# A change to a kernel

A Trainium2 kernel in Tile. Each change is traced through the code before it is run; then its result is given, and at the end why.

## The inputs

The reference program's inputs, by name, type and shape:

~~~text
L0_attn_x: float32 [4, 512, 128]
L0_attn_ln_g: float32 [128]
L0_attn_ln_b: float32 [128]
L0_attn_mh_g: float32 [8, 64]
L0_attn_mh_b: float32 [8, 64]
L0_attn_W_up_l: float32 [256, 128]
L0_attn_b_up_l: float32 [256]
L0_attn_W_up_r: float32 [512, 128]
L0_attn_b_up_r: float32 [512]
L0_attn_W_down: float32 [128, 512]
L0_attn_b_down: float32 [128]
L0_attn_conv_w: float32 [4]
L0_attn_conv_b: float32 []
L0_attn_W_skip: float32 [512, 256]
L0_attn_b_skip: float32 [512]
L0_attn_W_i: float32 [8, 256]
L0_attn_b_i: float32 [8]
L0_attn_W_f: float32 [8, 256]
L0_attn_b_f: float32 [8]
L0_attn_W_o: float32 [512, 256]
L0_attn_b_o: float32 [512]
L0_attn_W_q: float32 [512, 256]
L0_attn_b_q: float32 [512]
L0_attn_W_k: float32 [512, 256]
L0_attn_b_k: float32 [512]
L0_attn_W_v: float32 [512, 256]
L0_attn_b_v: float32 [512]
L0_ffn_w_router: float32 [128, 8]
L0_ffn_w1: float32 [8, 128, 512]
L0_ffn_b1: float32 [8, 512]
L0_ffn_w2: float32 [8, 512, 128]
L0_ffn_b2: float32 [8, 128]
~~~

## The kernel

This version passes the check below.

~~~python
from contextlib import ExitStack
import concourse.bass as bass
import concourse.tile as tile
from concourse import mybir
from concourse._compat import with_exitstack
F32 = mybir.dt.float32
F32R = mybir.dt.float32r
BF16 = mybir.dt.bfloat16
I32 = mybir.dt.int32
AF = mybir.ActivationFunctionType
ALU = mybir.AluOpType
AX = mybir.AxisListType
B, S, D = 4, 512, 128
P = 128
NT = S // P
E, F = 8, 512
NF = F // P
H, HD = 8, 64
HID = H * HD
NC = HID // P
UP = 2 * D
NU = UP // P
K = 4
CAP = 15.0
EPS_LN, EPS_IN = 1e-5, 1e-6
MAGIC = 0x5F3759DF
C_B1, C_B2, C_BUPL, C_BSH = 0, 32, 40, 42
C_BUPR, C_BQ, C_BK, C_BSKIP, C_MHG, C_MHB = 50, 54, 58, 62, 66, 70
C_LNG, C_LNB, C_N = 74, 75, 76
R_BV, R_BO, R_BD, R_CW, R_CB, R_N = 0, 512, 1024, 1152, 1156, 1157
W_Q, W_K, W_SKIP, W_V, W_O, W_N = 0, 512, 1024, 1536, 2048, 2560
K_ID, K_U, K_REV, K_TOK = 0, P, 2 * P, 2 * P + E
K_WR, K_COL = 2 * P + E + 16, 2 * P + 2 * E + 16
A_C, A_R, A_V, A_O, A_N = 0, 256, 768, 1280, 1792
X_Q, X_K, X_SKIP, X_G, X_N = 0, 512, 1024, 1536, 1576
GF = 32
G_ROW, G_LEN, G_BIG = 64, 3, 256.0
BANKS = {"mm": 2, "at": 2, "nm": 2, "fm": 2}
BUFS = {
    "wa": 4, "w12": 2, "hT": 10, "yea": 2, "stg": 6, "xl": 4, "xe": 2, "xTa": 2, "yg": 4,
    "hf": 4, "hh": 5, "hl": 5, "w": 4, "k": 2, "q": 2, "qt": 2, "u": 2, "kt": 2, "r": 2,
    "xn": 2, "xc": 2, "dh": 4, "an": 2, "kw": 2, "dn": 2, "st": 2, "hsm": 2, "hv": 2, "hy": 2,
    "ha": 2, "hna": 2, "hnb": 2, "rst": 2, "rmv": 2, "rna": 2, "rnb": 2,
}
GROUPS = {"a": (4, 128), "b": (12, 320)}
@with_exitstack
def kernel_body(ctx, tc, t, out):
    nc = tc.nc
    V, A, G, PE = nc.vector, nc.scalar, nc.gpsimd, nc.tensor
    const = ctx.enter_context(tc.tile_pool(name="const", bufs=1))
    wk = ctx.enter_context(tc.tile_pool(name="wk", bufs=1))
    ps = ctx.enter_context(tc.tile_pool(name="ps", bufs=1, space=bass.MemoryType.PSUM))
    count = [0]
    def nm(s):
        count[0] += 1
        return f"{s}_{count[0]}"
    def psum(shape, tag):
        return ps.tile(shape, F32, tag=tag, name=nm("p" + tag), bufs=BANKS[tag])
    def sb(shape, tag, dtype=F32):
        return wk.tile(shape, dtype, tag=tag, name=nm(tag), bufs=BUFS.get(tag, 1))
    sizes = {
        F32: B * NT * D + K_COL + C_N + P + P + 8 + 4 * (3 * NT + NT * E // 2) + NC * D + R_N + 2 + 2 * NT * 2 * (HD + 1) + 2 + 4 * NC,
        F32R: 2 * A_N + 2 * NU * X_N + H * P + NC * P + S,
    }
    stretch = {d: const.tile([P, n], d, name=f"held{k}") for k, (d, n) in enumerate(sizes.items())}
    used = dict.fromkeys(sizes, 0)
    def held(shape, name, dtype=F32):
        n = 1
        for k in shape[1:]:
            n *= k
        c = used[dtype]
        used[dtype] += n
        assert used[dtype] <= sizes[dtype]
        d = stretch[dtype][0 : shape[0], c : c + n]
        if len(shape) == 3:
            d = d.rearrange("p (a b) -> p a b", a=shape[1])
        return d
    def load(name, shape, src):
        d = held(shape, name)
        nc.sync.dma_start(out=d, in_=src)
        return d
    def f32(ap):
        return ap.bitcast(F32)
    xs = [held([P, NT, D], f"x{b}") for b in range(B)]
    def load_x(b):
        nc.sync.dma_start(out=xs[b], in_=t["x"][b].rearrange("(i p) d -> p i d", p=P))
    load_x(0)
    kst = held([P, K_COL + C_N], "kst")
    nc.sync.dma_start(out=kst, in_=t["kst"])
    ident = kst[:, K_ID : K_ID + P]
    wr = kst[:, K_WR : K_WR + E]
    col = kst[:, K_COL : K_COL + C_N]
    rev = kst[:, K_REV : K_REV + E]
    tok = {"a": kst[:, K_TOK : K_TOK + 4], "b": kst[:, K_TOK + 4 : K_TOK + 16]}
    zero = sb([P, 512], "zero")
    G.memset(zero, 0.0)
    ones = held([P, P], "ones")
    G.memset(ones, 1.0)
    ustr = held([P, P // 2], "ustr").bitcast(BF16)
    V.tensor_copy(ustr, kst[:, K_U : K_U + P])
    onesb = held([P, P // 2], "onesb").bitcast(BF16)
    V.tensor_copy(onesb, ones)
    over = held([P, 8], "over")
    n_over = [0]
    scr, ysc = {}, {}
    for g, (n, C) in GROUPS.items():
        scr[g] = tc.dram_tile([E * C + n * P, D], F32, name=f"scr_{g}")
        ysc[g] = tc.dram_tile([E * C, D], F32, name=f"ysc_{g}")
    before = {g: [] for g in GROUPS}
    def raw(ins):
        return getattr(ins, "ins", ins)
    def after(ins, other):
        tc.add_manual_dep(
            ins, other.name,
            mybir.DependencyInfo(mybir.DependencyClass.Sync, mybir.DependencyReason.DATA),
            reason="rows of a mixture",
        )
    def clear(g):
        for r in range(0, E * GROUPS[g][1], 512):
            ins = nc.sync.dma_start(
                out=scr[g][r : r + 512].rearrange("(p q) d -> p (q d)", p=P), in_=zero
            )
            before[g].append(raw(ins))
    def gather(R, tile, rows, n):
        ins = raw(nc.sync.dma_start(
            out=tile, in_=scr[R["g"]][rows : rows + n * P].rearrange("(e p) d -> p e d", p=P)
        ))
        if not R["read"]:
            before[R["g"]] = []
        R["read"].append(ins)
        before[R["g"]].append(ins)
        for other in R["mine"]:
            after(ins, other)
        return ins
    clear("a")
    def rsqrt(y, v, shape, tag):
        a, b = sb(shape, tag + "na"), sb(shape, tag + "nb")
        V.tensor_scalar(y.bitcast(I32), v.bitcast(I32), 1, None, ALU.logical_shift_right)
        V.tensor_scalar(y.bitcast(I32), y.bitcast(I32), -1, MAGIC, ALU.mult, ALU.add)
        for _ in range(3):
            V.tensor_tensor(a, y, y, ALU.mult)
            V.scalar_tensor_tensor(b, a, -0.5, v, ALU.mult, ALU.mult)
            V.scalar_tensor_tensor(y, b, 1.5, y, ALU.add, ALU.mult)
    def product(p, terms):
        n = len(terms) * 3
        k = 0
        for lh, ll, rh, rl in terms:
            for l, r in ((lh, rh), (lh, rl), (ll, rh)):
                PE.matmul(p, l, r, start=(k == 0), stop=(k == n - 1))
                k += 1
    def split(h, l, w, eng=None):
        A.copy(h, w)
        (eng or G).tensor_tensor(l, w, f32(h), ALU.subtract)
    def choose(lg, n, wgt, oh):
        wide = [P, n, E]
        lgs, eq = sb(wide, "clg"), sb(wide, "ceq")
        mx, sm = sb([P, n, 1], "cmx"), sb([P, n, 1], "csm")
        fi = sb([P, n, 1], "cfi")
        V.tensor_copy(lgs, lg)
        V.tensor_reduce(mx, lgs, AX.X, ALU.max)
        V.tensor_tensor(eq, lgs, mx.to_broadcast(wide), ALU.is_equal)
        V.tensor_tensor(eq, eq, rev.unsqueeze(1).to_broadcast(wide), ALU.mult)
        V.tensor_reduce(fi, eq, AX.X, ALU.max)
        V.tensor_tensor(oh, eq, fi.to_broadcast(wide), ALU.is_equal)
        V.tensor_tensor(lgs, lgs, mx.to_broadcast(wide), ALU.subtract)
        A.activation(lgs, lgs, AF.Exp)
        V.tensor_reduce(sm, lgs, AX.X, ALU.add)
        V.tensor_scalar(sm, sm, 2.0, None, ALU.mult)
        V.reciprocal(wgt, sm)
        return fi
    chosen = {
        g: held([P, n * E // 2], f"oh{g}").bitcast(BF16).rearrange("p (n e) -> p n e", e=E)
        for g, (n, _) in GROUPS.items()
    }
    spots = {
        f"{g}{k}": [held([P, NT], f"{x}{g}{k}") for x in ("si", "gi", "wgt")]
        for g, (n, _) in GROUPS.items() for k in range(n // NT)
    }
    def group(g):
        return {"g": g, "mine": [], "read": [], "seqs": []}
    def route(b, R, tag="fm"):
        g, k = R["g"], len(R["seqs"])
        C = GROUPS[g][1]
        n, id_ = NT, f"{g}{k}"
        st, mv = sb([P, n, 6], "rst"), sb([P, n, 2], "rmv")
        xl = sb([P, n, D], "xl")
        x = xs[b]
        for j in range(n):
            V.bn_stats(st[:, j, :], x[:, j, :])
            V.bn_aggr(mv[:, j, :], st[:, j, :])
        va, rs = sb([P, n], "rva"), sb([P, n], "rrs")
        V.tensor_scalar(va, mv[:, :, 1], EPS_LN, None, ALU.add)
        rsqrt(rs, va, [P, n], "r")
        for j in range(n):
            V.tensor_scalar(
                xl[:, j, :], x[:, j, :], mv[:, j, 0:1], rs[:, j : j + 1],
                ALU.subtract, ALU.mult,
            )
        yield
        tp = psum([P, n, P], tag)
        for j in range(n):
            PE.transpose(tp[:, j, :], xl[:, j, :], ident)
        xT = sb([P, n, P], "rxT")
        A.copy(xT, tp)
        lg = psum([P, n, E], tag)
        for j in range(n):
            PE.matmul(lg[:, j, :], xT[:, j, :], wr, start=True, stop=True)
        oh = chosen[g]
        now = oh[:, k * n : (k + 1) * n, :]
        si, gi, wgt = spots[id_]
        si, gi, wgt = si.bitcast(I32), gi.bitcast(I32), wgt.unsqueeze(2)
        fi = choose(lg, n, wgt, now)
        yield
        wide = [P, n, E]
        t8, rk = sb(wide, "rt8"), sb([P, n, 1], "rrk")
        rp = psum(wide, tag)
        PE.matmul(rp, ustr, now, start=True, stop=False, skip_group_check=True)
        for j in range((k + 1) * n - 1):
            i = max(0, j + 1 - k * n)
            PE.matmul(
                rp[:, i:, :], onesb, oh[:, j : j + 1, :].to_broadcast([P, n - i, E]),
                start=False, stop=(i == n - 1), skip_group_check=True,
            )
        V.tensor_tensor(t8, rp, now, ALU.mult)
        V.tensor_reduce(rk, t8, AX.X, ALU.add)
        ec, pg = sb([P, n, 1], "rec"), sb([P, 1], "rpg")
        d, pos = sb([P, n, 1], "rd"), sb([P, n, 1], "rpos")
        V.tensor_scalar(ec, fi, -float(C), float(E * C), ALU.mult, ALU.add)
        V.tensor_tensor(pos, ec, rk, ALU.add)
        V.tensor_tensor(d, tok[g][:, k * n : (k + 1) * n].unsqueeze(2), pos, ALU.subtract)
        V.scalar_tensor_tensor(d, rk, float(C), d, ALU.is_ge, ALU.mult)
        V.tensor_tensor(si.unsqueeze(2), pos, d, ALU.add)
        V.scalar_tensor_tensor(gi.unsqueeze(2), rk, float(C - 1), ec, ALU.min, ALU.add)
        o = n_over[0]
        n_over[0] += 1
        V.tensor_reduce(pg, rk.rearrange("p n o -> p (n o)"), AX.X, ALU.max)
        V.tensor_scalar(over[:, o : o + 1], pg, float(C), None, ALU.is_ge)
        R["seqs"].append((b, si, gi, wgt, xl))
    def scatter(R, k, js=range(NT)):
        _, si, _, _, xl = R["seqs"][k]
        for j in js:
            ins = G.indirect_dma_start(
                out=scr[R["g"]],
                out_offset=bass.IndirectOffsetOnAxis(ap=si[:, j : j + 1], axis=0),
                in_=xl[:, j, :], in_offset=None,
            )
            ins = raw(ins)
            for other in R["mine"]:
                tc.declare_no_dep(ins, other, reason="distinct rows")
            for other in before[R["g"]]:
                after(ins, other)
            R["mine"].append(ins)
    def w_of(e, tile):
        nc.sync.dma_start(out=tile, in_=t["w12"][e])
        return tile[:, 0:F], tile[:, F:].rearrange("p (c d) -> p c d", d=D)
    def bias1(e, c):
        return col[:, C_B1 + e * NF + c : C_B1 + e * NF + c + 1]
    def fetch_a(then=None):
        ws = []
        for e in range(E):
            if e == E // 2 and then is not None:
                then()
            ws.append(w_of(e, sb([P, 2 * F], "wa")))
        return ws
    def experts_a(R, tags, ws, then=None):
        g, C = "a", GROUPS["a"][1]
        turn = [0]
        def bank(shape):
            turn[0] += 1
            return psum(shape, tags[turn[0] % len(tags)])
        b2 = sb([P, E, D], "b2")
        xes = []
        for e0 in range(0, E, 4):
            xe = sb([P, 4, D], "xe")
            xes.append(xe)
            ins = gather(R, xe, e0 * C, 4)
        with tc.issue_after(ins):
            nc.sync.dma_start(out=b2, in_=t["b2"].partition_broadcast(P))
            if then is not None:
                then()
        for e0 in range(0, E, 4):
            xe = xes[e0 // 4]
            tp = bank([P, 4, P])
            for k in range(4):
                PE.transpose(tp[:, k, :], xe[:, k, :], ident)
            xT = sb([P, 4, P], "xTa")
            A.copy(xT, tp)
            ye = sb([P, 4, D], "yea")
            yp = bank([P, 4, D])
            for k in range(4):
                e = e0 + k
                w1e, w2e = ws[e]
                hT = [sb([P, C], "hT") for c in range(NF)]
                hp = bank([P, NF, C])
                for c in range(NF):
                    PE.matmul(
                        hp[:, c, :], w1e[:, c * P : (c + 1) * P], xT[:, k, :],
                        start=True, stop=True,
                    )
                for c in range(NF):
                    if c < 2:
                        A.activation(hT[c], hp[:, c, :], AF.Relu, bias=bias1(e, c))
                    else:
                        V.tensor_scalar(hT[c], hp[:, c, :], bias1(e, c), 0.0, ALU.add, ALU.max)
                for c in range(NF):
                    PE.matmul(
                        yp[:, k, :], hT[c], w2e[:, c, :], start=(c == 0), stop=(c == NF - 1)
                    )
            V.tensor_tensor(ye, yp, b2[:, e0 : e0 + 4, :], ALU.add)
            nc.scalar.dma_start(
                out=ysc[g][e0 * C : (e0 + 4) * C].rearrange("(e p) d -> p e d", p=P), in_=ye
            )
    def experts_b(R):
        g, C = "b", GROUPS["b"][1]
        n = 2 * C // P
        parts = ((0, 3), (3, n))
        xT, yT, hs = {}, {}, {}
        def enter(q):
            xe = sb([P, n, D], "xe")
            gather(R, xe, 2 * q * C, n)
            xh, xl = sb([P, 2 * C], "xTh", F32R), sb([P, 2 * C], "xTl", F32R)
            for s0, s1 in parts:
                tp = psum([P, s1 - s0, P], "fm")
                for s in range(s0, s1):
                    PE.transpose(tp[:, s - s0, :], xe[:, s, :], ident)
                f = slice(s0 * P, s1 * P)
                tpf = tp.rearrange("p s t -> p (s t)")
                A.copy(xh[:, f], tpf)
                V.tensor_tensor(xl[:, f], tpf, f32(xh[:, f]), ALU.subtract)
            xT[q] = xh, xl
            yT[q] = sb([P, 2 * C], "yT")
        def first(e):
            q, k = divmod(e, 2)
            f = slice(k * C, (k + 1) * C)
            xh, xl = xT[q]
            w = sb([P, 2 * F], "w12")
            nc.sync.dma_start(out=w, in_=t["w12"][e])
            w1h, w1l = sb([P, F], "w1h", F32R), sb([P, F], "w1l", F32R)
            w2h, w2l = sb([P, F], "w2h", F32R), sb([P, F], "w2l", F32R)
            split(w1h, w1l, w[:, 0:F])
            split(w2h, w2l, w[:, F:], V)
            hs[e] = []
            for c in range(NF):
                cc = slice(c * P, (c + 1) * P)
                hp = psum([P, C], "fm")
                product(hp, [(w1h[:, cc], w1l[:, cc], xh[:, f], xl[:, f])])
                hf = sb([P, C], "hf")
                A.activation(hf, hp, AF.Relu, bias=bias1(e, c))
                hh, hl = sb([P, C], "hh", F32R), sb([P, C], "hl", F32R)
                V.tensor_copy(hh, hf)
                (V, G)[c % 2].tensor_tensor(hl, hf, f32(hh), ALU.subtract)
                hs[e].append((w2h[:, cc], w2l[:, cc], hh, hl))
        def second(e):
            q, k = divmod(e, 2)
            yp = psum([P, C], "fm")
            product(yp, hs[e])
            A.activation(
                yT[q][:, k * C : (k + 1) * C], yp, AF.Identity,
                bias=col[:, C_B2 + e : C_B2 + e + 1],
            )
        def leave(q):
            rows = slice(2 * q * C, 2 * (q + 1) * C)
            ye = sb([P, n, D], "ye")
            for s0, s1 in parts:
                tp = psum([P, s1 - s0, P], "fm")
                for s in range(s0, s1):
                    PE.transpose(tp[:, s - s0, :], yT[q][:, s * P : (s + 1) * P], ident)
                V.tensor_copy(ye[:, s0:s1, :], tp)
            nc.sync.dma_start(out=ysc[g][rows].rearrange("(s p) d -> p s d", p=P), in_=ye)
        enter(0)
        first(0)
        for e in range(E):
            if e + 1 < E:
                if (e + 1) % 2 == 0:
                    enter((e + 1) // 2)
                first(e + 1)
            second(e)
            if e % 2 == 1:
                leave(e // 2)
    def combine(R, k, js=range(NT), store=False):
        b, _, gi, wgt, _ = R["seqs"][k]
        for j in js:
            x = xs[b][:, j, :]
            yg = sb([P, D], "yg")
            G.indirect_dma_start(
                out=yg, out_offset=None, in_=ysc[R["g"]],
                in_offset=bass.IndirectOffsetOnAxis(ap=gi[:, j : j + 1], axis=0),
            )
            V.scalar_tensor_tensor(x, yg, wgt[:, j, :], x, ALU.mult, ALU.add)
            if store:
                nc.sync.dma_start(out=out[b, j * P : (j + 1) * P], in_=x)
    wah, wal = held([P, A_N], "wah", F32R), held([P, A_N], "wal", F32R)
    wxh, wxl = held([P, NU, X_N], "wxh", F32R), held([P, NU, X_N], "wxl", F32R)
    wd = held([P, NC, D], "wd")
    row = held([P, R_N], "row")
    selc, psel = held([P, H, P], "selc", F32R), held([P, NC, P], "psel", F32R)
    pst = held([P, S], "pst", F32R)
    bgate = held([H, 2], "bgate")
    cst = [held([P, NT, 2 * (HD + 1)], f"cst{k}") for k in range(2)]
    hb = held([P, 2 + NC], "hb")
    bk8 = held([P, NC], "bk8")
    bsk = held([P, NC], "bsk")
    mg8 = held([P, NC], "mg8")
    staged = {}
    def load_weights():
        nc.sync.dma_start(out=row, in_=t["rows"].partition_broadcast(P))
        def fetch(name, src, n=512):
            staged[name] = sb([P, n], "stg")
            nc.sync.dma_start(out=staged[name], in_=src)
        staged["up"] = sb([P, K - 1 + 2 * UP], "up")
        nc.sync.dma_start(out=staged["up"], in_=t["w_up"])
        fetch("right", t["w_up_r"])
        for w0 in (W_V, W_O):
            for u in range(NU):
                fetch((w0, u), t["w_proj"][u, :, w0 : w0 + HID])
        fetch("gate", t["w_gate"], NU * (X_N - X_G))
        nc.sync.dma_start(out=bgate, in_=t["gbias"])
        for q in range(4):
            fetch(q, t["sels"][:, q * 512 : (q + 1) * 512])
        for w0 in (W_K, W_Q, W_SKIP):
            for u in range(NU):
                fetch((w0, u), t["w_proj"][u, :, w0 : w0 + HID])
        nc.sync.dma_start(out=wd, in_=t["w_down"].rearrange("p (c d) -> p c d", d=D))
    def derive_weights():
        V.tensor_scalar(bgate, bgate, 1.0 / CAP, None, ALU.mult)
        for k in range(2):
            G.memset(cst[k], 0.0)
            G.memset(cst[k][0:HD, 0, HD : HD + 1], 1.0)
            G.memset(cst[k][HD:P, 0, 2 * HD + 1 : 2 * HD + 2], 1.0)
        lng, lnb = col[:, C_LNG : C_LNG + 1], col[:, C_LNB : C_LNB + 1]
        wul = staged["up"][:, 0 : K - 1 + UP]
        nat = staged["up"][:, K - 1 + UP :].rearrange("p (u d) -> p u d", d=D)
        wc = sb([P, UP], "wc")
        bsh = col[:, C_BSH : C_BSH + NU * K].rearrange("p (u k) -> p u k", k=K)
        bc = sb([P, NU], "bc")
        for m in range(K):
            tap = row[:, R_CW + m : R_CW + m + 1]
            if m == 0:
                V.tensor_scalar(wc, wul[:, 0:UP], tap, None, ALU.mult)
                V.tensor_scalar(
                    bc, bsh[:, :, 0], tap, row[:, R_CB : R_CB + 1], ALU.mult, ALU.add
                )
            else:
                V.scalar_tensor_tensor(wc, wul[:, m : m + UP], tap, wc, ALU.mult, ALU.add)
                V.scalar_tensor_tensor(bc, bsh[:, :, m], tap, bc, ALU.mult, ALU.add)
        wur = staged["right"]
        bp = psum([P, NU + NC + NU, 1], "mm")
        for u in range(NU):
            PE.matmul(bp[:, u, :], wc[:, u * P : (u + 1) * P], lnb, start=True, stop=True)
        for c in range(NC):
            PE.matmul(
                bp[:, NU + c, :], wur[:, c * P : (c + 1) * P], lnb, start=True, stop=True
            )
        for u in range(NU):
            PE.matmul(
                bp[:, NU + NC + u, :], wul[:, K - 1 + u * P : K - 1 + (u + 1) * P], lnb,
                start=True, stop=True,
            )
        bl = sb([P, NU], "bl")
        V.tensor_tensor(hb[:, 0:NU], bp[:, 0:NU, 0], bc, ALU.add)
        V.tensor_tensor(
            hb[:, NU:], bp[:, NU : NU + NC, 0], col[:, C_BUPR : C_BUPR + NC], ALU.add
        )
        V.tensor_tensor(bl, bp[:, NU + NC :, 0], col[:, C_BUPL : C_BUPL + NU], ALU.add)
        V.tensor_scalar(bk8, col[:, C_BK : C_BK + NC], HD ** -0.5, None, ALU.mult)
        V.tensor_scalar(mg8, col[:, C_MHG : C_MHG + NC], HD ** 0.5, None, ALU.mult)
        V.tensor_tensor(
            bsk, col[:, C_BSKIP : C_BSKIP + NC], col[:, C_MHB : C_MHB + NC], ALU.add
        )
        V.tensor_scalar(wc, wc, lng, None, ALU.mult)
        split(wah[:, A_C : A_C + UP], wal[:, A_C : A_C + UP], wc)
        V.tensor_scalar(wur, wur, lng, None, ALU.mult)
        split(wah[:, A_R : A_R + HID], wal[:, A_R : A_R + HID], wur, V)
        bb = sb([P, NU, P], "bb")
        for u in range(NU):
            V.tensor_scalar(bb[:, u, :], ones, bl[:, u : u + 1], None, ALU.mult)
        for a0, w0, r0 in ((A_V, W_V, R_BV), (A_O, W_O, R_BO)):
            ws = [staged[w0, u] for u in range(NU)]
            pp, pb = psum([P, HID], "mm"), psum([P, HID], "mm")
            for u in range(NU):
                PE.matmul(pp, nat[:, u, :], ws[u], start=(u == 0), stop=(u == NU - 1))
            for u in range(NU):
                PE.matmul(pb, bb[:, u, :], ws[u], start=(u == 0), stop=(u == NU - 1))
            V.tensor_tensor(row[:, r0 : r0 + HID], pb, row[:, r0 : r0 + HID], ALU.add)
            w = sb([P, HID], "wf")
            A.activation(w, pp, AF.Copy, scale=lng)
            split(wah[:, a0 : a0 + HID], wal[:, a0 : a0 + HID], w)
        split(
            wxh[:, :, X_G:X_N], wxl[:, :, X_G:X_N],
            staged["gate"].rearrange("p (u c) -> p u c", u=NU),
        )
        for q, dst in enumerate((selc[:, 0:4, :], selc[:, 4:8, :], psel, pst)):
            V.tensor_copy(dst if q == 3 else dst.rearrange("p h t -> p (h t)"), staged[q])
        for x0, w0 in ((X_K, W_K), (X_Q, W_Q), (X_SKIP, W_SKIP)):
            for u in range(NU):
                w = staged[w0, u]
                if w0 == W_K:
                    V.tensor_scalar(w, w, HD ** -0.5, None, ALU.mult)
                split(
                    wxh[:, u, x0 : x0 + HID], wxl[:, u, x0 : x0 + HID], w, (G, V)[u]
                )
    seqs = [dict() for _ in range(B)]
    pairs = [dict() for _ in range(B * NC)]
    def norm(s):
        q, x = seqs[s], xs[s]
        st, mv = sb([P, NT, 6], "lst"), sb([P, NT, 2], "lmv")
        for i in range(NT):
            V.bn_stats(st[:, i, :], x[:, i, :])
            V.bn_aggr(mv[:, i, :], st[:, i, :])
        va, rs = sb([P, 2, NT], "lva"), sb([P, 2, NT], "lrs")
        V.tensor_scalar(va[:, 0, :], mv[:, :, 1], EPS_LN, None, ALU.add)
        V.tensor_scalar(
            va[:, 1, :], mv[:, :, 1], 1.0 + EPS_IN, EPS_LN * EPS_IN, ALU.mult, ALU.add
        )
        rsqrt(rs, va, [P, 2, NT], "l")
        xn = sb([P, NT, D], "xn")
        for i in range(NT):
            V.tensor_scalar(
                xn[:, i, :], x[:, i, :], mv[:, i, 0:1], rs[:, 1, i : i + 1],
                ALU.subtract, ALU.mult,
            )
        sc, bi = sb([P, NT, 1], "lsc"), sb([P, NT, 1], "lbi")
        V.scalar_tensor_tensor(
            bi, mv[:, :, 0:1], -1.0, rs[:, 0, :].unsqueeze(2), ALU.mult, ALU.mult
        )
        V.tensor_scalar(sc, rs[:, 0, :].unsqueeze(2), 1.0, None, ALU.add)
        for i in range(NT):
            A.activation(
                x[:, i, :], x[:, i, :], AF.Identity, bias=bi[:, i, :], scale=sc[:, i, :]
            )
        G.tensor_tensor(
            x, x, row[:, R_BD : R_BD + D].unsqueeze(1).to_broadcast([P, NT, D]), ALU.add
        )
        tp = psum([P, NT, P], "mm")
        for i in range(NT):
            PE.transpose(tp[:, i, :], xn[:, i, :], ident)
        q["nh"], q["nl"] = sb([P, S], "xnh", F32R), sb([P, S], "xnl", F32R)
        tpf = tp.rearrange("p i t -> p (i t)")
        A.copy(q["nh"], tpf)
        V.tensor_tensor(q["nl"], tpf, f32(q["nh"]), ALU.subtract)
    def conv(s):
        q = seqs[s]
        q["ch"], q["cl"] = sb([P, NU, S], "xch", F32R), sb([P, NU, S], "xcl", F32R)
        for u in range(NU):
            p = psum([P, S], "mm")
            w = slice(A_C + u * P, A_C + (u + 1) * P)
            product(p, [(wah[:, w], wal[:, w], q["nh"], q["nl"])])
            xc = sb([P, S], "xc")
            A.activation(xc, p, AF.Silu, bias=hb[:, u : u + 1])
            V.tensor_copy(q["ch"][:, u, :], xc)
            V.tensor_tensor(q["cl"][:, u, :], xc, f32(q["ch"][:, u, :]), ALU.subtract)
    def from_conv(p, q, c0, n):
        product(
            p,
            [
                (wxh[:, u, c0 : c0 + n], wxl[:, u, c0 : c0 + n], q["ch"][:, u, :], q["cl"][:, u, :])
                for u in range(NU)
            ],
        )
    def gates(s):
        q = seqs[s]
        p = psum([GF + H, S], "mm")
        from_conv(p, q, X_G, X_N - X_G)
        gi, gf, gs = sb([H, S], "gi"), sb([H, S], "gf"), sb([H, S], "gs")
        R = sb([H, NT, 1], "gR")
        A.activation(gi, p[0:H, :], AF.Tanh, bias=bgate[:, 0:1], scale=1.0 / CAP)
        A.activation(gf, p[GF : GF + H, :], AF.Tanh, bias=bgate[:, 1:2], scale=1.0 / CAP)
        V.tensor_tensor_scan(
            gs, ones[0:H, 0:1].to_broadcast([H, S]), gf, 0.0, ALU.mult, ALU.add
        )
        V.tensor_tensor(gi, gi, gs, ALU.subtract)
        V.tensor_tensor_scan(gf, gi, gi, 0.0, ALU.max, ALU.max)
        G.memset(R[:, 0, :], 0.0)
        V.tensor_copy(
            R[:, 1:NT, :], gf.rearrange("h (i t) -> h i t", t=P)[:, 0 : NT - 1, P - 1 : P]
        )
        gi3, gf3 = (g.rearrange("h (i t) -> h i t", t=P) for g in (gi, gf))
        gs3 = gs.rearrange("h (i t) -> h i t", t=P)
        V.tensor_tensor(gs3, R.to_broadcast([H, NT, P]), gf3, ALU.subtract)
        g2 = gf3[:, 0:3, :]
        V.tensor_tensor(
            g2, gi3[:, 0:3, :], R[:, 1:NT, :].to_broadcast([H, 3, P]), ALU.subtract
        )
        V.tensor_tensor(gi3, gi3, R.to_broadcast([H, NT, P]), ALU.subtract)
        m = pst
        V.tensor_copy(m[0:H, :], gs)
        V.tensor_tensor(m[GF : GF + H, :], gs, f32(m[0:H, :]), ALU.subtract)
        gt = psum([P, 7, H], "at")
        for i in range(NT):
            PE.transpose(gt[:, i, :], gi3[:, i, :], ident[0:H, 0:H])
        for i in range(3):
            PE.transpose(gt[:, NT + i, :], g2[:, i, :], ident[0:H, 0:H])
        q["an"], q["kw"] = sb([P, NT, H], "an"), sb([P, 3, H], "kw")
        A.activation(q["an"], gt[:, 0:NT, :], AF.Copy, scale=CAP)
        A.activation(q["kw"], gt[:, NT:, :], AF.Exp, scale=CAP)
    def values(s):
        q = seqs[s]
        q["va"] = sb([P, NT, H, HD + 1], "va")
        G.memset(q["va"][:, :, :, HD : HD + 1], 1.0)
        for i in range(NT):
            p = psum([P, HID], ("nm", "mm")[i % 2])
            r = slice(i * P, (i + 1) * P)
            w = slice(A_V, A_V + HID)
            product(p, [(q["nh"][:, r], q["nl"][:, r], wah[:, w], wal[:, w])])
            V.tensor_tensor(
                q["va"][:, i, :, 0:HD],
                p.rearrange("p (h d) -> p h d", d=HD),
                row[:, R_BV : R_BV + HID].rearrange("p (h d) -> p h d", d=HD),
                ALU.add,
            )
    def outgate(s):
        q = seqs[s]
        q["th"] = sb([P, NT, HID], "th")
        for i in range(NT):
            p = psum([P, HID], ("at", "mm")[i % 2])
            r = slice(i * P, (i + 1) * P)
            w = slice(A_O, A_O + HID)
            product(p, [(q["nh"][:, r], q["nl"][:, r], wah[:, w], wal[:, w])])
            V.tensor_tensor(q["th"][:, i, :], p, row[:, R_BO : R_BO + HID], ALU.add)
            A.activation(q["th"][:, i, :], q["th"][:, i, :], AF.Tanh, scale=0.5)
    turn = [0]
    def bank(j):
        turn[0] += 1
        return "fm" if 4 <= j < 11 and turn[0] % 2 else "at"
    def keys(j):
        s, c = divmod(j, NC)
        q, h = seqs[s], pairs[j]
        p = psum([P, S], "mm")
        from_conv(p, q, X_K + c * P, P)
        h["k"] = sb([P, S], "k")
        A.activation(h["k"], p, AF.Identity, bias=bk8[:, c : c + 1])
    def queries(j):
        s, c = divmod(j, NC)
        q, h = seqs[s], pairs[j]
        p = psum([P, S], "mm")
        from_conv(p, q, X_Q + c * P, P)
        h["q"] = sb([P, S], "q")
        A.activation(h["q"], p, AF.Identity, bias=col[:, C_BQ + c : C_BQ + c + 1])
    def decays(j):
        s, c = divmod(j, NC)
        q, h = seqs[s], pairs[j]
        h["w"] = []
        for k in range(2):
            p = psum([P, NT, P], bank(j))
            PE.matmul(
                p.rearrange("p i t -> p (i t)"), selc[:, 2 * c + k, :], pst, start=True, stop=True
            )
            w = sb([P, NT, P], "w")
            for i in range(NT):
                A.activation(
                    w[:, i, :], p[:, i, :], AF.Exp,
                    bias=q["an"][:, i, 2 * c + k : 2 * c + k + 1], scale=CAP,
                )
            G.affine_select(
                out=w, in_=w, pattern=[[0, NT], [1, P]], compare_op=ALU.is_ge,
                fill=0.0, base=0, channel_multiplier=-1,
            )
            h["w"].append(w)
    def carried(j):
        s, c = divmod(j, NC)
        q, h = seqs[s], pairs[j]
        p = psum([P, S], bank(j))
        PE.matmul(p, psel[:, c, :], pst, start=True, stop=True)
        h["E"] = sb([P, S], "E")
        A.activation(h["E"], p, AF.Exp, scale=CAP)
        h["qt"] = sb([P, S], "qt")
        G.tensor_tensor(h["qt"], h["q"], h["E"], ALU.mult)
        p = psum([P, 3, 2, HD], "mm")
        for i in range(3):
            PE.transpose(
                p[:, i].rearrange("p k d -> p (k d)"), h["k"][:, i * P : (i + 1) * P], ident
            )
        h["kt"] = sb([P, 3, 2, HD], "kt")
        V.tensor_tensor(
            h["kt"], p,
            q["kw"][:, :, 2 * c : 2 * c + 2].unsqueeze(3).to_broadcast([P, 3, 2, HD]),
            ALU.mult,
        )
    def states(j):
        s, c = divmod(j, NC)
        q, h = seqs[s], pairs[j]
        C = h["C"] = cst[j % 2]
        p = psum([P, 3, HD + 1], bank(j))
        for i in range(3):
            for k in range(2):
                PE.matmul(
                    p[k * HD : (k + 1) * HD, i, :], h["kt"][:, i, k, :],
                    q["va"][:, i, 2 * c + k, :], start=True, stop=True,
                )
        for i in range(3):
            for k in range(2):
                r, f = slice(k * HD, (k + 1) * HD), slice(k * (HD + 1), (k + 1) * (HD + 1))
                V.scalar_tensor_tensor(
                    C[r, i + 1, f], C[r, i, f], h["E"][r, (i + 1) * P - 1 : (i + 1) * P],
                    p[r, i, :], ALU.mult, ALU.add,
                )
    def scores(j):
        s, c = divmod(j, NC)
        h = pairs[j]
        for k in range(2):
            r = slice(k * HD, (k + 1) * HD)
            p = psum([P, NT, P], bank(j))
            for i in range(NT):
                f = slice(i * P, (i + 1) * P)
                PE.matmul(p[:, i, :], h["k"][r, f], h["q"][r, f], start=True, stop=True)
            V.tensor_tensor(h["w"][k], h["w"][k], p, ALU.mult)
    def mix(j):
        s, c = divmod(j, NC)
        q, h = seqs[s], pairs[j]
        u = h["u"] = sb([P, NT, 2, HD], "u")
        dn = sb([P, NT, 2], "dn")
        st = sb([P, NT, 2, 6], "st")
        for g in range(2):
            p = psum([P, 2, 2, HD + 1], "nm")
            for il in range(2):
                i = 2 * g + il
                PE.matmul(
                    p[:, il].rearrange("p k d -> p (k d)"), h["qt"][:, i * P : (i + 1) * P],
                    h["C"][:, i, :], start=(il == 0), stop=False, skip_group_check=True,
                )
                for k in range(2):
                    PE.matmul(
                        p[:, il, k, :], h["w"][k][:, i, :], q["va"][:, i, 2 * c + k, :],
                        start=False, stop=(il == 1 and k == 1), skip_group_check=True,
                    )
            V.tensor_scalar(
                dn[:, 2 * g : 2 * g + 2, :], p[:, :, :, HD], 1.0, (4.0 * EPS_IN * HD) ** 0.5,
                ALU.max, ALU.mult,
            )
            for il in range(2):
                i = 2 * g + il
                V.scalar_tensor_tensor(
                    u[:, i], q["th"][:, i, c * P : (c + 1) * P].rearrange("p (k d) -> p k d", d=HD),
                    1.0, p[:, il, :, 0:HD], ALU.add, ALU.mult,
                )
            for il in range(2):
                for k in range(2):
                    V.bn_stats(st[:, 2 * g + il, k, :], u[:, 2 * g + il, k, :])
        shape = [P, NT, 2]
        sm, v, y = sb(shape, "hsm"), sb(shape, "hv"), sb(shape, "hy")
        a, tt = sb(shape, "ha"), G.tensor_tensor
        tt(sm, st[:, :, :, 1], st[:, :, :, 4], ALU.add)
        tt(a, st[:, :, :, 1], st[:, :, :, 4], ALU.subtract)
        G.tensor_scalar(a, a, (HD / 4.0) ** 0.5, None, ALU.mult)
        tt(v, st[:, :, :, 2], st[:, :, :, 5], ALU.add)
        tt(a, a, a, ALU.mult)
        tt(dn, dn, dn, ALU.mult)
        tt(v, v, a, ALU.add)
        tt(v, v, dn, ALU.add)
        rsqrt(y, v, shape, "h")
        u8 = u.rearrange("p i k d -> p (i k) d")
        wide = [P, 2 * NT, HD]
        V.scalar_tensor_tensor(
            u8, sm.rearrange("p i k -> p (i k)").unsqueeze(2).to_broadcast(wide), -0.5, u8,
            ALU.mult, ALU.add,
        )
        tt(u8, u8, y.rearrange("p i k -> p (i k)").unsqueeze(2).to_broadcast(wide), ALU.mult)
    def rights(s):
        q = seqs[s]
        q["r"] = sb([P, NC, S], "r")
        for c in range(NC):
            p = psum([P, S], "mm")
            w = slice(A_R + c * P, A_R + (c + 1) * P)
            product(p, [(wah[:, w], wal[:, w], q["nh"], q["nl"])])
            A.activation(q["r"][:, c, :], p, AF.Silu, bias=hb[:, NU + c : NU + c + 1])
    def skips(j):
        s, c = divmod(j, NC)
        q, h = seqs[s], pairs[j]
        p = psum([P, S], "mm")
        from_conv(p, q, X_SKIP + c * P, P)
        h["sk"] = sb([P, S], "sk")
        A.activation(h["sk"], p, AF.Identity, bias=bsk[:, c : c + 1])
    def gated(j):
        s, c = divmod(j, NC)
        q, h = seqs[s], pairs[j]
        p = psum([P, NT, P], "mm")
        for i in range(NT):
            PE.transpose(p[:, i, :], h["u"][:, i].rearrange("p k d -> p (k d)"), ident)
        z = q["r"][:, c, :]
        V.scalar_tensor_tensor(
            h["sk"], p.rearrange("p i t -> p (i t)"), mg8[:, c : c + 1],
            h["sk"], ALU.mult, ALU.add,
        )
        G.tensor_tensor(z, h["sk"], z, ALU.mult)
    def down(s):
        q = seqs[s]
        p = psum([P, NT, D], "mm")
        for i in range(NT):
            for c in range(NC):
                PE.matmul(
                    p[:, i, :], q["r"][:, c, i * P : (i + 1) * P], wd[:, c, :],
                    start=(c == 0), stop=(c == NC - 1),
                )
        V.tensor_tensor(xs[s], p, xs[s], ALU.add)
    def block(hook=None):
        hook = hook or (lambda *at: None)
        norm(0)
        conv(0)
        hook(-1, "end")
        rights(0)
        values(0)
        outgate(0)
        gates(0)
        keys(0)
        queries(0)
        decays(0)
        carried(0)
        states(0)
        N = B * NC
        for j in range(N):
            s, c = divmod(j, NC)
            last = c == NC - 1
            scores(j)
            if not last:
                decays(j + 1)
            if c > 0:
                skips(j - 1)
            if not last:
                keys(j + 1)
            if c > 0:
                gated(j - 1)
            if not last:
                queries(j + 1)
            hook(j, "mid")
            mix(j)
            if last:
                skips(j)
                if s + 1 < B:
                    if s == 0:
                        hook(j, "norm")
                        norm(s + 1)
                    conv(s + 1)
                    rights(s + 1)
                    values(s + 1)
                    outgate(s + 1)
                    gates(s + 1)
                    keys(j + 1)
                    queries(j + 1)
                gated(j)
                down(s)
                hook(j, "down")
            if j + 1 < N:
                if last:
                    decays(j + 1)
                carried(j + 1)
                states(j + 1)
            hook(j, "end")
            if c == 1 and 0 < s < B - 1:
                norm(s + 1)
    def dense(b):
        st, mv = sb([P, NT, 6], "lst"), sb([P, NT, 2], "lmv")
        x, xl = xs[b], sb([P, NT, D], "xl")
        for i in range(NT):
            V.bn_stats(st[:, i, :], x[:, i, :])
            V.bn_aggr(mv[:, i, :], st[:, i, :])
        va, rs = sb([P, NT], "vaa"), sb([P, NT], "rsa")
        V.tensor_scalar(va, mv[:, :, 1], EPS_LN, None, ALU.add)
        rsqrt(rs, va, [P, NT], "ra")
        for i in range(NT):
            V.tensor_scalar(
                xl[:, i, :], x[:, i, :], mv[:, i, 0:1], rs[:, i : i + 1],
                ALU.subtract, ALU.mult,
            )
        tp = psum([P, NT, P], "mm")
        for i in range(NT):
            PE.transpose(tp[:, i, :], xl[:, i, :], ident)
        xT = sb([P, NT, P], "xT")
        A.copy(xT, tp)
        lg = psum([P, NT, E], "at")
        for i in range(NT):
            PE.matmul(lg[:, i, :], xT[:, i, :], wr, start=True, stop=True)
        oh = sb([P, NT, E], "ohd")
        wgt = sb([P, NT, 1], "dw")
        choose(lg, NT, wgt, oh)
        for e in range(E):
            w1e, w2e = w_of(e, sb([P, 2 * F], "w12"))
            b2 = sb([P, D], "yg")
            nc.sync.dma_start(out=b2, in_=t["b2"][e : e + 1].partition_broadcast(P))
            m = sb([P, NT, 1], "rrk")
            V.tensor_tensor(m, oh[:, :, e : e + 1], wgt, ALU.mult)
            yp = psum([P, NT, D], "nm")
            hT = [sb([P, S], "dh") for _ in range(NF)]
            for c in range(NF):
                hp = psum([P, S], "at")
                PE.matmul(
                    hp, w1e[:, c * P : (c + 1) * P], xT.rearrange("p i t -> p (i t)"),
                    start=True, stop=True,
                )
                A.activation(hT[c], hp, AF.Relu, bias=bias1(e, c))
            for i in range(NT):
                for c in range(NF):
                    PE.matmul(
                        yp[:, i, :], hT[c][:, i * P : (i + 1) * P], w2e[:, c, :],
                        start=(c == 0), stop=(c == NF - 1),
                    )
            ye = sb([P, NT, D], "dy")
            V.tensor_tensor(ye, yp, b2.unsqueeze(1).to_broadcast([P, NT, D]), ALU.add)
            for i in range(NT):
                V.scalar_tensor_tensor(
                    x[:, i, :], ye[:, i, :], m[:, i, :], x[:, i, :], ALU.mult, ALU.add
                )
    def run(steps):
        for _ in steps:
            pass
    ra, rb = group("a"), group("b")
    ws = fetch_a(lambda: [load_x(b) for b in range(1, B)])
    run(route(0, ra))
    scatter(ra, 0)
    for b in range(1, B):
        run(route(b, rb, "mm"))
    experts_a(ra, ("fm", "at", "nm"), ws, lambda: (clear("b"), load_weights()))
    for b in range(1, B):
        scatter(rb, b - 1)
    combine(ra, 0)
    derive_weights()
    r2, step = [], []
    def hook(j, at):
        s, c = divmod(j, NC)
        if at == "norm":
            combine(rb, 0)
        elif at == "down" and s < 3:
            if s == 0:
                r2.append(group("b"))
            step.append(route(s, r2[0], "mm" if s < 2 else "fm"))
            next(step[-1])
            if s == 2:
                run(step.pop())
        elif at == "mid" and c == 0 and step:
            next(step[-1])
        elif j < 0:
            experts_b(rb)
        elif at == "end":
            if c == 0 and step:
                run(step.pop())
            if s == 1:
                combine(rb, 1 + c // 2, (2 * (c % 2), 2 * (c % 2) + 1))
            if s == 3:
                if c < 2:
                    scatter(r2[0], 2, (2 * c, 2 * c + 1))
            elif s > 0:
                scatter(r2[0], s - 1, (c,))
    block(hook)
    ra = group("a")
    run(route(3, ra, "mm"))
    scatter(ra, 0)
    experts_b(r2[0])
    for k in range(3):
        combine(r2[0], k, store=True)
    experts_a(ra, ("at", "nm", "mm"), fetch_a())
    combine(ra, 0, store=True)
    ov = sb([P, 1], "ov")
    V.tensor_reduce(ov, over, AX.X, ALU.add)
    fp = psum([1, 1], "mm")
    PE.matmul(fp, ov, ones[:, 0:1], start=True, stop=True)
    flag = sb([1, 1], "flag", I32)
    V.tensor_copy(flag, fp)
    full = nc.values_load(flag[0:1, 0:1], min_val=0, max_val=4 * P)
    with tc.If(full != 0):
        for b in range(B):
            load_x(b)
            dense(b)
        block()
        for b in range(B):
            dense(b)
            nc.sync.dma_start(out=out[b].rearrange("(i p) d -> p i d", p=P), in_=xs[b])
def _layout(a):
    import numpy as np
    def f(name):
        return np.asarray(a["L0_attn_" + name])
    def chunks(v):
        return v.reshape(-1, P).T
    bl = np.concatenate([np.zeros(K - 1, np.float32), f("b_up_l")])
    shifted = np.stack([bl[m : m + UP] for m in range(K)], 1).reshape(NU, P, K)
    cols = np.concatenate(
        [
            chunks(np.asarray(a["L0_ffn_b1"])),
            chunks(np.asarray(a["L0_ffn_b2"])),
            chunks(f("b_up_l")),
            shifted.transpose(1, 0, 2).reshape(P, NU * K),
            chunks(f("b_up_r")),
            chunks(f("b_q")),
            chunks(f("b_k")),
            chunks(f("b_skip")),
            chunks(f("mh_g")),
            chunks(f("mh_b")),
            chunks(f("ln_g")),
            chunks(f("ln_b")),
        ],
        1,
    )
    rows = np.concatenate(
        [f("b_v"), f("b_o"), f("b_down"), f("conv_w"), f("conv_b").reshape(1)]
    )
    def by_chunk(v):
        return v.reshape(-1, P, v.shape[1]).transpose(1, 0, 2).reshape(P, -1)
    gate = np.zeros((UP, X_N - X_G), np.float32)
    gate[:, 0:H], gate[:, GF : GF + H] = f("W_i").T, f("W_f").T
    p = np.arange(P)
    sel = np.zeros((P, H, P), np.float32)
    psel = np.zeros((P, NC, P), np.float32)
    pst = np.zeros((P, S), np.float32)
    for h in range(H):
        for r in (h, GF + h):
            sel[r, h, :] = 1.0
            psel[r, h // 2, (h % 2) * HD : (h % 2 + 1) * HD] = 1.0
    for r in range(-(-P // G_LEN)):
        sel[G_ROW + r, :, :] = np.where(p // G_LEN > r, -G_BIG, 0.0)
        pst[G_ROW + r] = np.tile(p // G_LEN == r, NT)
    tok = [
        E * c + np.arange(n)[None, :] * P + p[:, None] for n, c in GROUPS.values()
    ]
    kst = np.concatenate(
        [
            np.eye(P), p[:, None] < p[None, :], np.tile(E - np.arange(E), (P, 1)), *tok,
            np.asarray(a["L0_ffn_w_router"]), cols,
        ],
        1,
        dtype=np.float32,
    )
    return {
        "x": f("x"),
        "rows": rows,
        "gbias": np.stack([f("b_i"), f("b_f")], 1),
        "b2": np.asarray(a["L0_ffn_b2"]),
        "w12": np.concatenate(
            [
                np.asarray(a["L0_ffn_w1"]),
                np.asarray(a["L0_ffn_w2"]).reshape(E, NF, P, D).transpose(0, 2, 1, 3).reshape(E, P, F),
            ],
            2,
        ),
        "w_up": np.concatenate(
            [np.zeros((P, K - 1), np.float32), f("W_up_l").T, by_chunk(f("W_up_l"))], 1
        ),
        "w_up_r": f("W_up_r").T,
        "w_proj": np.concatenate(
            [f(n).T for n in ("W_q", "W_k", "W_skip", "W_v", "W_o")], 1
        ).reshape(NU, P, W_N),
        "w_gate": by_chunk(gate),
        "w_down": by_chunk(f("W_down").T),
        "sels": np.concatenate([sel.reshape(P, H * P), psel.reshape(P, NC * P), pst], 1),
        "kst": kst,
    }
def kernel(**inputs):
    import numpy as _np
    import concourse.bacc as _bacc
    import concourse.tile as _tile
    from concourse import mybir as _mybir
    from concourse.bass_utils import run_bass_kernel_spmd as _run
    nc = _bacc.Bacc("TRN2", target_bir_lowering=False, num_devices=1)
    arrays, args = {}, {}
    for name, a in _layout(inputs).items():
        a = _np.ascontiguousarray(a)
        arrays[f"in_{name}_dram"] = a
        args[name] = nc.dram_tensor(
            f"in_{name}_dram", a.shape, _mybir.dt.from_np(a.dtype), kind="ExternalInput"
        ).ap()
    out = nc.dram_tensor(
        "out_0_dram", (B, S, D), _mybir.dt.from_np(_np.dtype("float32")), kind="ExternalOutput"
    ).ap()
    with _tile.TileContext(nc, auto_bufs=True, schedule_with_timeline_sim=True) as tc:
        kernel_body(tc, args, out)
    r = _run(nc, [arrays], core_ids=[0])
    return r.results[0]["out_0_dram"]
~~~

## The check

Each version is built for the chip and then run in the instruction-level simulator with its race detector on. The run must end, and the outputs must be finite and agree with the reference within bounds. A version can fail by a data race, a semaphore race, a deadlock, NaN or inf, wrong values, a read of memory that it has not written, or a refusal by the build. The simulator fills memory that was never written with NaN and refuses most reads of bytes that still belong to an earlier tile. Tile gives a tile its slot at its first write; tiles of one tag take their slots in the order in which the code first writes them, while other ready work may be reordered; a deadlock over slots is found when the kernel is built.

## Change 1, to the kernel above

~~~diff
--- before.py
+++ after.py
@@ -59,7 +59,7 @@
     def sb(shape, tag, dtype=F32):
         return wk.tile(shape, dtype, tag=tag, name=nm(tag), bufs=BUFS.get(tag, 1))
     sizes = {
-        F32: B * NT * D + K_COL + C_N + P + P + 8 + 4 * (3 * NT + NT * E // 2) + NC * D + R_N + 2 + 2 * NT * 2 * (HD + 1) + 2 + 4 * NC,
+        F32: B * NT * D + K_COL + C_N + P + P + 8 + 4 * (3 * NT + NT * E // 2) + NC * D + R_N + 2 + 2 * NT * (HD + 1) + 2 + 4 * NC,
         F32R: 2 * A_N + 2 * NU * X_N + H * P + NC * P + S,
     }
     stretch = {d: const.tile([P, n], d, name=f"held{k}") for k, (d, n) in enumerate(sizes.items())}
@@ -396,7 +396,7 @@
     selc, psel = held([P, H, P], "selc", F32R), held([P, NC, P], "psel", F32R)
     pst = held([P, S], "pst", F32R)
     bgate = held([H, 2], "bgate")
-    cst = [held([P, NT, 2 * (HD + 1)], f"cst{k}") for k in range(2)]
+    cst = [held([P, NT, HD + 1], f"cst{k}") for k in range(2)]
     hb = held([P, 2 + NC], "hb")
     bk8 = held([P, NC], "bk8")
     bsk = held([P, NC], "bsk")
@@ -425,8 +425,7 @@
         V.tensor_scalar(bgate, bgate, 1.0 / CAP, None, ALU.mult)
         for k in range(2):
             G.memset(cst[k], 0.0)
-            G.memset(cst[k][0:HD, 0, HD : HD + 1], 1.0)
-            G.memset(cst[k][HD:P, 0, 2 * HD + 1 : 2 * HD + 2], 1.0)
+            G.memset(cst[k][:, 0, HD : HD + 1], 1.0)
         lng, lnb = col[:, C_LNG : C_LNG + 1], col[:, C_LNB : C_LNB + 1]
         wul = staged["up"][:, 0 : K - 1 + UP]
         nat = staged["up"][:, K - 1 + UP :].rearrange("p (u d) -> p u d", d=D)
@@ -688,12 +687,10 @@
                     q["va"][:, i, 2 * c + k, :], start=True, stop=True,
                 )
         for i in range(3):
-            for k in range(2):
-                r, f = slice(k * HD, (k + 1) * HD), slice(k * (HD + 1), (k + 1) * (HD + 1))
-                V.scalar_tensor_tensor(
-                    C[r, i + 1, f], C[r, i, f], h["E"][r, (i + 1) * P - 1 : (i + 1) * P],
-                    p[r, i, :], ALU.mult, ALU.add,
-                )
+            V.scalar_tensor_tensor(
+                C[:, i + 1, :], C[:, i, :], h["E"][:, (i + 1) * P - 1 : (i + 1) * P], p[:, i, :],
+                ALU.mult, ALU.add,
+            )
     def scores(j):
         s, c = divmod(j, NC)
         h = pairs[j]
@@ -714,10 +711,12 @@
             p = psum([P, 2, 2, HD + 1], "nm")
             for il in range(2):
                 i = 2 * g + il
-                PE.matmul(
-                    p[:, il].rearrange("p k d -> p (k d)"), h["qt"][:, i * P : (i + 1) * P],
-                    h["C"][:, i, :], start=(il == 0), stop=False, skip_group_check=True,
-                )
+                for k in range(2):
+                    r = slice(k * HD, (k + 1) * HD)
+                    PE.matmul(
+                        p[:, il, k, :], h["qt"][r, i * P : (i + 1) * P], h["C"][r, i, :],
+                        start=(il + k == 0), stop=False, skip_group_check=True,
+                    )
                 for k in range(2):
                     PE.matmul(
                         p[:, il, k, :], h["w"][k][:, i, :], q["va"][:, i, 2 * c + k, :],
~~~

### Trace

1. The diff, hunk by hunk.
 - `sizes[F32]`: the `cst` term goes from `2 * NT * 2 * (HD + 1)` to `2 * NT * (HD + 1)`.
 - `cst`: each buffer goes from [128, 4, 130] to [128, 4, 65].
 - `derive_weights`: the two half-partition memsets of ones become one on `cst[k][:, 0, HD : HD + 1]`.
 - `states`: six half-partition updates on VectorE become three over all 128 partitions, reading bank `p` and `h["E"]`.
 - `mix`: one K=128, N=130 matmul per `il` becomes two matmuls on partitions 0:64 and 64:128, N=65 each, into the same `nm` tile. The start flag becomes `il + k == 0`.

2. Size of the held stretch. The old term is 2·4·2·65 = 1040 floats and the new one is 2·4·65 = 520. `held([P, NT, HD + 1])` consumes 4·65 = 260 per buffer, 520 for both. The stretch shrinks by exactly what the two calls stop taking, so `assert used[dtype] <= sizes[dtype]` keeps its margin. SBUF use falls by 2080 bytes per partition.

3. Initial contents. Does every read of `cst` find written bytes under the new layout? `G.memset(cst[k], 0.0)` covers all 4 × 65 columns, then the ones go to column 64 of chunk 0 on all 128 partitions. Formerly rows 0:64 had their one at column 64 and rows 64:128 at column 129, which is column 64 of the second half. The compact form holds the same two blocks one above the other. Both memsets are on GpSimd and overlap, each core keeps its own partitions, and Tile tracks the overlap. The contents agree.

4. The state update. Trip i=0: `C[:, 1, :]` = `C[:, 0, :]` × `E[:, 127:128]` + `p[:, 0, :]`. `p` is [128, 3, 65], 780 bytes, and its two partition halves come from
 `p[k * HD : (k + 1) * HD, i, :], h["kt"][:, i, k, :]`.
 Rows 0:64 hold head 2c and rows 64:128 hold head 2c+1. The per-partition scalar was already cut by `r`, so the full-height one carries the same values. Trip i=1 reads chunk 1, which trip 0 wrote, and trip i=2 writes chunk 3 from chunk 2. Tile orders each read after the write. One tensor input lies in PSUM and the other in SBUF; all start at partition 0. Legal, and numerically equal to the six updates.

5. Numbers in the carried product. Formerly qt (K=128) times a block-diagonal C, where the zeros removed the other head. Now `h["qt"][r, ...]` times `h["C"][r, i, :]` contracts only the 64 rows of head k, giving [128, 65] into `p[:, il, k, :]`. Shapes: stationary [64, 128], moving [64, 65], output [128, 65]. The same sum, with the zero terms absent. `scores` already uses fp32 operands at partition 64, with both operands starting at the same partition, so the operand starts are legal.

6. Accumulation bits. `p` is [128, 2, 2, 65] fp32 = 1040 bytes, one bank. At il=0, k=0 start is true: the bank's bits are cleared in all four quadrants and columns 0:65 are overwritten. At il=0, k=1 start is false: columns 65:130 have clear bits, so they are overwritten and set. The value matmuls then add. At il=1 both carried matmuls find columns 130:260 clear and overwrite them. Only one start is used per bank, so no partial sum loses its bits. In issue order the flags are correct, for g=0 and g=1 alike.

7. Concurrency on the array. Do the two new matmuls run one after the other into the bank? The k=0 matmul occupies rows 0:64, because its operands start at partition 0 with 64 rows. The k=1 matmul occupies rows 64:128. These are different row tiles of one tiling mode. The Trainium skill's TensorE page says that matmuls on distinct row groups run concurrently, a few ns apart. Its PSUM page says that different row tiles may not access the same bank at the same time, that software must order them, and that such writes to one bank × quadrant were measured to raise a collision or, at 1 to 2 columns, wrong sums.
 Here both outputs span partitions 0:128 and lie in the same `nm` bank, with 65 fp32 columns each. Disjoint columns do not help, since the rule goes by bank and quadrant.

8. What could order them? They are adjacent in the TensorE stream. Nothing in `mix` waits between k=0 and k=1, and no other engine reads or writes `p` there. Tile gives two TensorE instructions in one bank only queue order, which is the exception named for row tiles: each needs its own PSUM tile. A wait on k=1 for `C` or `qt` is met by the same events as k=0, since `C[:, i, :]` and `qt` come from full-height instructions, so no dependency on k=0's completion arises. The value matmuls that follow have K=128, fill all rows, and so are no partner row tile.

9. Comparison with existing row-tiled code. `scores` also slices `r` at 0:64 and 64:128, but takes `p = psum([P, NT, P], bank(j))` inside its k loop. Each row tile therefore writes its own bank. The old `mix` used only K=128 matmuls in its bank. The half-height writes in `states` are column tiles with K=128, which may share a bank on disjoint partitions. The pattern of two row tiles in one bank is new.

10. How often. Per `mix(j)` there are g=0,1 and il=0,1, so four such pairs; with 16 values of j, 64 pairs in the main block. The first is at j=0, g=0, il=0. At il=1 the preceding matmul is K=128, then the pair again stands adjacent.

11. Weighing. Layout, initialisation, values, start flags and space all close. The remaining fault is the pair of row-tiled matmuls writing one `nm` bank with nothing between them. The forecast is that the race check reports a PSUM bank conflict at the first `mix`. If the detector did not model row-tile concurrency, the numbers would come out right and the version would pass; that is the main uncertainty.

Verdict before the run: it fails with a data race (chance of passing: 24 in 100).

### Result

The version failed with a data race.

~~~text
PsumBankConflict: PSUM bank conflict (core 0): PE WRITE(pnm_461_1684) and the earlier PE WRITE(pnm_461_1684) both use PSUM bank 3, partitions 0-31, and nothing orders them: the earlier instruction is PE instruction #480 and engine PE is only synchronized with PE instructions through #471. PSUM collision: two Tensor Engine matmuls from different row tiles (stationary operands at SBUF partitions 0 and 64, tiling mode 64x128) write the same PSUM bank quadrant (partitions 0-127 and 0-127) without ordering. The PE array runs different row tiles of one tiling mode concurrently; on trn2 this is NRT error 1004 (PSUM_COLLISION) at 4 or more fp32 columns per matmul and silently wrong sums at 1-2 columns.
Prior Instruction I-1685 :  PE Matmult wait:S[Pool_49]>=39 out=[dt.float32@pnm_461_1684_set:[[260, 128], [1, 65]]] in=[dt.float32@held0_64_set+4459:[[4997, 64], [1, 65]], dt.float32@qt_444_1617_set:[[512, 64], [1, 128]]] start_tensor_calc=True stop_tensor_calc=False tile_size=(64, 128) tile_position=(0, 0)  update:S[PE_49]++1
Current Instruction I-1686 :  PE Matmult out=[dt.float32@pnm_461_1684_set+65:[[260, 128], [1, 65]]] in=[dt.float32@held0_64_set+324267:[[4997, 64], [1, 65]], dt.float32@qt_444_1617_set+32768:[[512, 64], [1, 128]]] start_tensor_calc=False stop_tensor_calc=False tile_size=(64, 128) tile_position=(64, 0) 
~~~

## Trying a fix

Steps 7 and 8 found it: I-1685 and I-1686 are the `k = 0` and `k = 1` carried matmuls, `tile_position` (0, 0) and (64, 0), both in `pnm_461_1684`, bank 3. Each row tile needs its own PSUM tile, with the readers recut to match.

~~~diff
--- before.py
+++ after.py
@@ -708,32 +708,27 @@
         dn = sb([P, NT, 2], "dn")
         st = sb([P, NT, 2, 6], "st")
-        for g in range(2):
-            p = psum([P, 2, 2, HD + 1], "nm")
-            for il in range(2):
-                i = 2 * g + il
-                for k in range(2):
-                    r = slice(k * HD, (k + 1) * HD)
-                    PE.matmul(
-                        p[:, il, k, :], h["qt"][r, i * P : (i + 1) * P], h["C"][r, i, :],
-                        start=(il + k == 0), stop=False, skip_group_check=True,
-                    )
-                for k in range(2):
-                    PE.matmul(
-                        p[:, il, k, :], h["w"][k][:, i, :], q["va"][:, i, 2 * c + k, :],
-                        start=False, stop=(il == 1 and k == 1), skip_group_check=True,
-                    )
+        for k in range(2):
+            r = slice(k * HD, (k + 1) * HD)
+            p = psum([P, NT, HD + 1], "nm")
+            for i in range(NT):
+                PE.matmul(
+                    p[:, i, :], h["qt"][r, i * P : (i + 1) * P], h["C"][r, i, :],
+                    start=(i == 0), stop=False, skip_group_check=True,
+                )
+                PE.matmul(
+                    p[:, i, :], h["w"][k][:, i, :], q["va"][:, i, 2 * c + k, :],
+                    start=False, stop=(i == NT - 1), skip_group_check=True,
+                )
             V.tensor_scalar(
-                dn[:, 2 * g : 2 * g + 2, :], p[:, :, :, HD], 1.0, (4.0 * EPS_IN * HD) ** 0.5,
+                dn[:, :, k], p[:, :, HD], 1.0, (4.0 * EPS_IN * HD) ** 0.5,
                 ALU.max, ALU.mult,
             )
-            for il in range(2):
-                i = 2 * g + il
+            for i in range(NT):
+                f = slice(c * P + k * HD, c * P + (k + 1) * HD)
                 V.scalar_tensor_tensor(
-                    u[:, i], q["th"][:, i, c * P : (c + 1) * P].rearrange("p (k d) -> p k d", d=HD),
-                    1.0, p[:, il, :, 0:HD], ALU.add, ALU.mult,
+                    u[:, i, k, :], q["th"][:, i, f], 1.0, p[:, i, 0:HD], ALU.add, ALU.mult,
                 )
-            for il in range(2):
-                for k in range(2):
-                    V.bn_stats(st[:, 2 * g + il, k, :], u[:, 2 * g + il, k, :])
+            for i in range(NT):
+                V.bn_stats(st[:, i, k, :], u[:, i, k, :])
         shape = [P, NT, 2]
         sm, v, y = sb(shape, "hsm"), sb(shape, "hv"), sb(shape, "hy")
~~~

Each `nm` tile now receives carried matmuls of one row position only, so the reported pair lands in two banks. A tile holds 4 × 65 floats, 1040 bytes, one bank; two are taken per `mix`, as before. One start per bank leaves the later columns clear. The readers cover all four chunks of one head. The remaining risk is a mistaken slice or a further ordering conflict on reuse of a bank, both judged small. Chance of passing: 88 in 100.

The patched version passed the check.

With one `nm` tile per row tile the conflict is gone and the compact `cst` is kept. The patch also puts a value matmul between the two row positions, and the pass alone does not separate the two differences; the message's rule points to the bank. The patched version was not run on a chip. The patch cures the fault. It gives up the adjacency of the two halves, since value matmuls now separate them, and each `mix` issues eight products with `q["th"]` instead of four. No other printed place needs mending: `scores` already takes a bank per `k`.

## Why change 1 failed

The deciding rule, stated by the message and by the Trainium skill's PSUM page, is that different row tiles may not write one bank at the same time and that software must order them. Before the change each carried matmul had K=128 and filled all rows, so it had no partner row tile and queue order was enough. A chip would be harmed: the page gives the collision error as measured for such writes.

The trace in hindsight. Step 7 decided it, and step 8 correctly found nothing between the two matmuls.

The result settles the doubt in step 11 whether the detector models row-tile concurrency: it does. The patched version gives each `k` its own bank, which supports step 9's contrast with `scores`. It also gives indirect support to the compact `cst` layout and the merged `states` update, which it keeps.

To carry over. When a K=128 matmul is split into two on partitions 0:64 and 64:128, check that each half writes its own PSUM tile. Disjoint columns and queue order do not protect two row tiles of one tiling mode in one bank and quadrant.
